# A change to a kernel

A Trainium2 kernel in Tile for eight cores. Each change is traced through the code before it is run; then its result is given, and at the end why.

## The inputs

From the reference program:

~~~python
kernel_name = 'mk_cond_seq_d1_seqx_r2_d9c5c8'
~~~

The reference program's inputs, by name, type and shape, before any split over the cores:

~~~text
x: bfloat16 [2, 2048, 512]
cond_1024: bfloat16 [2, 512]
L0_cond_Wc: bfloat16 [512, 3072]
L0_cond_bc: bfloat16 [3072]
L0_cond_Wq: bfloat16 [512, 512]
L0_cond_bq: bfloat16 [512]
L0_cond_Wk: bfloat16 [512, 512]
L0_cond_bk: bfloat16 [512]
L0_cond_Wv: bfloat16 [512, 512]
L0_cond_bv: bfloat16 [512]
L0_cond_Wo: bfloat16 [512, 512]
L0_cond_bo: bfloat16 [512]
L0_cond_W1: bfloat16 [512, 2048]
L0_cond_b1: bfloat16 [2048]
L0_cond_W2: bfloat16 [2048, 512]
L0_cond_b2: bfloat16 [512]
~~~

## The kernel

This version passes the check below.

~~~python
import contextlib
from concourse import bass, mybir
from concourse.libnrt import (
    TRN2_NUM_CORES_PER_NODE,
    PhysicalAddress,
    get_dma_mask_from_physical,
    logical_to_physical_core_id,
)
from concourse.kernels.custom_comms.operand import DstId, remote_transfer
BF = mybir.dt.bfloat16
F32 = mybir.dt.float32
ALU = mybir.AluOpType
AF = mybir.ActivationFunctionType
ET = mybir.EngineType
NODE = TRN2_NUM_CORES_PER_NODE
GROUPS = [list(range(8))]
S = 2048
H = 512
EPS = 1e-5
LMIN = 1e-26
LMAX = 1e30
BQ = [512, 512, 512, 256, 256]
SL = [0, 1, 2, 3, 3]
RO = [0, 0, 0, 0, 64]
BR = [n // 4 for n in BQ]
NQB = 5
NCH = 4
PLAIN = (0, 1, 2, 3, 4, 5, 8, 12, 13)
PSUM = bass.MemoryType.PSUM
def input_shard_spec():
    return {}
def _phys(arm, rank):
    node_id_4 = arm.node_id_4
    lg = arm.logical % NODE
    return logical_to_physical_core_id(lg - lg % 8 + rank, node_id_4 & 1, trn_type="TRN2")
def _pick(ps, pd, taken, n):
    free = get_dma_mask_from_physical(ps, pd) & ~taken
    mine = [e for e in range(16) if free >> e & 1][:n]
    assert len(mine) == n, (ps, pd, hex(free))
    return sum(1 << e for e in mine)
def kernel(tc, ins, outs):
    nc = tc.nc
    out = outs[0]
    ins = {k: v[(slice(None),) * len(v.shape)] for k, v in ins.items()}
    x = ins["x"].rearrange("b s f -> (b s) f")
    Wc, bc = ins["L0_cond_Wc"], ins["L0_cond_bc"]
    cond = ins["cond_1024"]
    Wq, Wk, Wv, Wo = (ins["L0_cond_W" + n] for n in "qkvo")
    bq, bk, bv, bo = (ins["L0_cond_b" + n] for n in "qkvo")
    W1, b1, W2, b2 = (ins["L0_cond_" + n] for n in ("W1", "b1", "W2", "b2"))
    pid = nc.sync.partition_id()
    bat = nc.sync.snap(pid // 4)
    grp = nc.sync.snap(pid % 4)
    es = contextlib.ExitStack()
    with es:
        es_r = es.enter_context(contextlib.ExitStack())
        es_m = contextlib.ExitStack()
        es_m.enter_context(tc.manual_schedule(engines={ET.PE, ET.Activation, ET.SP, ET.DVE, ET.Pool}))
        cst = es.enter_context(tc.tile_pool(name="cst", bufs=1))
        sm = es.enter_context(tc.tile_pool(name="sm", bufs=6))
        pp = es.enter_context(tc.tile_pool(name="pp", bufs=6))
        yp = es.enter_context(tc.tile_pool(name="yp", bufs=2))
        ps_s = es.enter_context(tc.tile_pool(name="ps_s", bufs=3, space=PSUM))
        ps_a = es.enter_context(tc.tile_pool(name="ps_a", bufs=1, space=PSUM))
        ps_m = es.enter_context(tc.tile_pool(name="ps_m", bufs=1, space=PSUM))
        early = contextlib.ExitStack()
        def T(shape, dt, name):
            return cst.tile(shape, dt, name=name)
        def mm(o, l, r, a, z, **kw):
            nc.tensor.matmul(o, l, r, start=a, stop=z, **kw)
        def bank(shape, dt):
            return ps_m.tile(shape, dt, name="ps")
        kT = [T([128, 512], BF, f"kT{c}") for c in range(NCH)]
        kS = [T([128, 512], BF, f"kS{c}") for c in range(NCH)]
        qT = [T([128, 512], BF, f"qT{c}") for c in range(NCH)]
        qS = [T([128, 512], BF, f"qS{c}") for c in range(NCH)]
        va = [T([128, 4, 4, 33], BF, f"va{c}") for c in range(NCH)]
        xnT = [T([128, 4, 512], BF, f"xnT{c}") for c in range(NCH)]
        wcgf = T([128, 16 * H], BF, "wcg")
        wcg = wcgf[:].rearrange("p (k n) -> p k n", k=4)
        wo = T([128, 4, H], BF, "wo")
        w1 = T([128, 4, 2048], BF, "w1")
        w2 = T([128, 16, H], BF, "w2")
        b1T = T([128, 16], BF, "b1T")
        bcT = T([128, 24], BF, "bcT")
        bcast = T([128, 4, H], BF, "bcast")
        xo = T([128, 4, H], BF, "xo")
        gath = [T([128, 8, H], BF, f"gath{q}") for q in range(3)]
        gath.append([wcgf[:, 2048 * i:2048 + 2048 * i].rearrange("p (a b) -> p a b", a=8) for i in range(2)])
        yall = T([128, 4, 4, 128], BF, "yall")
        bqkv = T([128, 3], BF, "bqkv")
        RL = T([128, 2 * NQB, 4, 2, 1], F32, "RL")
        flg = T([1, 8, 16], F32, "flg")
        nc.gpsimd.memset(RL[:], 1.0)
        onec = T([128, 1], F32, "onec")
        nc.gpsimd.memset(onec[:], 1.0)
        wmk = T([128, 4, 128], BF, "wmk")
        wmq = T([128, 4, 128], BF, "wmq")
        wmv = T([128, 4, 128], BF, "wmv")
        cT = T([128, 4], BF, "cT")
        xs = early.enter_context(tc.tile_pool(name="xs", bufs=16))
        ea = early.enter_context(tc.tile_pool(name="ea", bufs=1))
        xw = early.enter_context(tc.tile_pool(name="xw", bufs=4))
        wca = ea.tile([128, 4, 1024], BF, name="wca")
        wqkv = [ea.tile([128, 4, 128], BF, name=f"w{n}") for n in "qkv"]
        Wcv = Wc.rearrange("(k p) n -> p k n", p=128)
        bcv = bc.rearrange("(j p) -> p j", p=128)
        nc.scalar.dma_start(out=wca[:, :, 0:512], in_=Wcv[:, :, 0:512])
        tiny = T([128, 1], F32, "tiny")
        nc.vector.memset(tiny[:], 0.0)
        nc.scalar.activation(tiny[:], tiny[:], AF.Exp)
        xt = {}
        def load_x(t):
            xt[t] = xs.tile([128, H], BF, name="xx")
            nc.sync.dma_start(out=xt[t][:], in_=x[bass.ds(bat * S + t * 128, 128), :])
        def load_w(i, W):
            nc.sync.dma_start(out=wqkv[i][:], in_=W.rearrange("(k p) n -> p k n", p=128)[:, :, bass.ds(grp * 128, 128)])
        load_x(0)
        nc.sync.dma_start(out=cT[:], in_=cond[bass.ds(bat, 1), :].rearrange("o (k p) -> p (o k)", p=128))
        for t in range(1, 4):
            load_x(t)
        nc.sync.dma_start(out=wca[:, :, 512:1024], in_=Wcv[:, :, 512:1024])
        nc.sync.dma_start(out=bcT[:, 0:8], in_=bcv[:, 0:8])
        load_w(1, Wk)
        load_w(0, Wq)
        for i, bb in ((1, bk), (0, bq), (2, bv)):
            nc.sync.dma_start(out=bqkv[:, i:i + 1], in_=bb[bass.ds(grp * 128, 128)].unsqueeze(1))
        load_x(4)
        load_x(5)
        load_w(2, Wv)
        for t in range(6, 16):
            load_x(t)
        ident = T([128, 128], BF, "ident")
        nc.gpsimd.memset(ident[:], 0.0)
        nc.gpsimd.affine_select(out=ident[:], in_=ident[:], compare_op=ALU.not_equal, fill=1.0,
                                base=0, pattern=[[-1, 128]], channel_multiplier=1)
        mhalf = T([128, 4], F32, "mhalf")
        nc.gpsimd.memset(mhalf[:], -0.5)
        for c in range(NCH):
            nc.gpsimd.memset(va[c][:, :, :, 32:33], 1.0)
        warm = T([128, 512], BF, "warm")
        wps = [ps_a.tile([128, 512], F32, name="acc")]
        def warmup(n):
            ps = wps[0]
            for _ in range(n):
                mm(ps[:], warm[:, 0:128], warm[:], True, True)
        c6T = T([128, 24], F32, "c6T")
        def cond_cols(j0, j1, w, wo_):
            ps = bank([128, 512], F32)
            for j in range(j0, j1):
                for k in range(4):
                    mm(ps[:, j - j0:j - j0 + 1], w[:, k, j * 128 - wo_:(j + 1) * 128 - wo_], sT[:, k:k + 1], k == 0, k == 3)
            nc.vector.tensor_add(c6T[:, j0:j1], ps[:, 0:j1 - j0], bcT[:, j0:j1])
        def stats(src, mv, ro=slice(0, 128)):
            st = sm.tile([128, 6], F32, name="st")
            nc.vector.bn_stats(st[ro], src)
            nc.vector.bn_aggr(mv, st[ro])
        def rstd(mv, rs, n, ro=slice(0, 128)):
            ve = sm.tile([128, 4], F32, name="ve")
            nc.vector.tensor_scalar_add(ve[ro, 0:n], mv, EPS)
            nc.gpsimd.tensor_tensor(rs, ve[ro, 0:n], mhalf[ro, 0:n], op=ALU.pow)
        xnt = {}
        lnp = {}
        def ln_stats(p, i=None):
            if i != 1:
                lnp[p] = sm.tile([128, 4, 2], F32, name="mv"), sm.tile([128, 4], F32, name="rs")
            mv, rs = lnp[p]
            for t in range(2) if i is None else (i,):
                stats(xt[2 * p + t][:], mv[:, t])
            if i != 0:
                rstd(mv[:, 0:2, 1], rs[:, 0:2], 2)
        def ln_norm(p, e1):
            mv, rs = lnp[p]
            for i, eng in ((0, nc.vector), (1, e1)):
                xnt[2 * p + i] = xw.tile([128, H], BF, name="xn")
                eng.tensor_scalar(xnt[2 * p + i][:], xt[2 * p + i][:], mv[:, i, 0:1], rs[:, i:i + 1],
                                  op0=ALU.subtract, op1=ALU.mult)
        def transposes(pt, t0):
            for i in range(2):
                for k in range(4):
                    nc.tensor.transpose(pt[:, k, i * 128:(i + 1) * 128], xnt[t0 + i][:, k * 128:(k + 1) * 128], ident[:])
        nc.vector.memset(warm[:], 0.0)
        warmup(16)
        mv0 = sm.tile([128, 4, 2], F32, name="mv")
        rs0 = sm.tile([128, 4], F32, name="rs")
        lnp[0] = mv0, rs0
        stats(xt[0][:], mv0[:, 0])
        stats(xt[1][:], mv0[:, 1])
        rstd(mv0[:, 0:2, 1], rs0[:, 0:2], 2)
        ec = T([128, 4], F32, "ec")
        rc = T([128, 4], F32, "rc")
        sT = T([128, 4], BF, "sT")
        def silu_c():
            nc.scalar.activation(ec[:], cT[:], AF.Exp, scale=-1.0)
            nc.vector.tensor_scalar_add(ec[:], ec[:], 1.0)
            nc.vector.reciprocal(rc[:], ec[:])
            nc.vector.tensor_mul(sT[:], rc[:], cT[:])
        silu_c()
        stats(xt[2][:], mv0[:, 2])
        ln_norm(0, nc.vector)
        stats(xt[3][:], mv0[:, 3])
        rstd(mv0[:, 2:4, 1], rs0[:, 2:4], 2)
        lnp[1] = mv0[:, 2:4], rs0[:, 2:4]
        pt0 = ps_s.tile([128, 2, 4, 256], BF, name="sp")
        transposes(pt0[:, 0], 0)
        nc.scalar.activation(xnT[0][:, :, 0:256], pt0[:, 0], AF.Copy)
        cond_cols(0, 8, wca, 0)
        sc1 = T([128, 4], F32, "sc1")
        nc.vector.tensor_scalar_add(sc1[:], c6T[:, 4:8], 1.0)
        shb = T([128, 4], BF, "shb")
        nc.vector.tensor_copy(shb[:], c6T[:, 0:4])
        ln_norm(1, nc.vector)
        warmup(3)
        transposes(pt0[:, 1], 2)
        psb = bank([128, 512], F32)
        for i in (1, 0, 2):
            for k in range(4):
                mm(psb[:, i:i + 1], wqkv[i][:, k], shb[:, k:k + 1], k == 0, k == 3)
        cqkv = T([128, 3], F32, "cqkv")
        for k in range(4):
            nc.scalar.activation(wmq[:, k, 0:128], wqkv[0][:, k], AF.Copy, scale=sc1[:, k:k + 1])
        for k in range(4):
            nc.vector.tensor_scalar_mul(wmk[:, k, 0:128], wqkv[1][:, k], sc1[:, k:k + 1])
        nc.vector.tensor_copy(xnT[0][:, :, 256:512], pt0[:, 1])
        nc.vector.tensor_add(cqkv[:], psb[:, 0:3], bqkv[:])
        for k in range(4):
            nc.gpsimd.tensor_scalar_mul(wmv[:, k], wqkv[2][:, k], sc1[:, k:k + 1])
        def proj(ps, w, o, c):
            for k in range(4):
                mm(ps, w[:, k, o:o + 128], xnT[c][:, k], k == 0, k == 3)
        warmup(2)
        pkk = ps_s.tile([128, 2, 512], F32, name="sp")
        pkq = ps_s.tile([128, 2, 512], F32, name="sp")
        proj(pkk[:, 0], wmk, 0, 0)
        proj(pkq[:, 0], wmq, 0, 0)
        ln_stats(2, 0)
        nc.vector.tensor_scalar_add(kT[0][:], pkk[:, 0], cqkv[:, 1:2])
        ln_stats(2, 1)
        nc.scalar.activation(qT[0][:], pkq[:, 0], AF.Identity, bias=cqkv[:, 0:1])
        ln_norm(2, nc.vector)
        ln_stats(3)
        half = {}
        def v_proj(c, hf):
            if hf == 0:
                half["v"] = bank([128, 4, 128], F32)
            ps = half["v"]
            for t in range(2 * hf, 2 * hf + 2):
                for k in range(4):
                    mm(ps[:, t], xnT[c][:, k, t * 128:(t + 1) * 128], wmv[:, k], k == 0, k == 3)
            if hf:
                nc.vector.tensor_copy(va[c][:, :, :, 0:32], ps[:].rearrange("p t (h d) -> p t h d", h=4))
        def chunk_T(c, h):
            if c == 1 and h == 1:
                pt = ps_a.tile([128, 4, 256], BF, name="acc")
            else:
                pt = bank([128, 4, 256], BF)
            transposes(pt, c * 4 + 2 * h)
            nc.vector.tensor_copy(xnT[c][:, :, h * 256:(h + 1) * 256], pt[:])
        def dup(dst, src):
            nc.sync.dma_start(out=dst[64:128, :], in_=src[0:64, :])
            nc.sync.dma_start(out=dst[0:64, :], in_=src[64:128, :])
        def chunk_P(w, dst, dS, i, c, hf):
            if hf == 0:
                half["p"] = bank([128, 512], F32)
            ps = half["p"]
            for k in range(2 * hf, 2 * hf + 2):
                mm(ps[:], w[:, k], xnT[c][:, k], k == 0, k == 3)
            if hf:
                nc.vector.tensor_scalar_add(dst[c][:], ps[:], cqkv[:, i:i + 1])
                dup(dS[c], dst[c])
        def chunk_K(c, hf):
            chunk_P(wmk, kT, kS, 1, c, hf)
            if hf:
                load_gates(c)
        def chunk_Q(c, hf):
            chunk_P(wmq, qT, qS, 0, c, hf)
        segs = [(0, [0]), (0, [1]), (1, [0]), (0, [2]), (1, [1]), (0, [3]), (1, [2, 3])]
        segs += [(q, [0, 1, 2, 3]) for q in range(2, NQB)]
        seq = []
        for q, cs in segs:
            step = 1024 // BQ[q]
            kts = range(cs[0] * 4, cs[-1] * 4 + 4, step)
            for pr in range(2):
                seq += [(q, pr, kt, kt == kts[0], kt == kts[-1], (cs[0] > 0, cs[-1] == 3)) for kt in kts]
        NIT = len(seq)
        slots = {}
        ptl = {}
        accs = {}
        accS = [[T([128, 4, 2, 33], F32, f"accS{q}{p}") for p in range(2)] for q in range(2)]
        ys = {}
        def qk_mm(tiles, q, pr, kt, plain):
            n = BQ[q]
            nk = 512 // n
            def qcols(t, r):
                if n == 512:
                    return t[r:r + 32, :]
                return t[r:r + 32, :].rearrange("p (s u c) -> p u s c", u=2, c=64)[:, q - 3]
            for kk in range(nk):
                for odd in range(2):
                    k1 = kt + odd * nk + kk
                    own = (pr == 0) != bool(odd) or plain
                    base = pr * 64 if plain else odd * 64
                    k_, q_ = (kT, qT) if own else (kS, qS)
                    for h in range(2):
                        r = base + h * 32
                        mm(tiles[odd][:, h, kk * n:(kk + 1) * n], k_[k1 // 4][r:r + 32, (k1 % 4) * 128:(k1 % 4 + 1) * 128],
                           qcols(q_[SL[q]], r), True, True, tile_position=(r, 0))
        def emit_qk(j):
            q, pr, kt = seq[j][:3]
            tiles = [ps_s.tile([128, 2, 512], F32, name="sp") for _ in range(2)]
            qk_mm(tiles, q, pr, kt, j in PLAIN)
            slots[j] = tiles
        def emit_exp(j, i):
            p = pp.tile([128, 2, 512], BF, name="p")
            nc.scalar.activation(p[:], slots[j][i][:], AF.Exp, scale=1.0 / 32.0)
            ptl[j, i] = p
        def emit_pv(j):
            q, pr, kt0, first, last, (cont, fin) = seq[j]
            ns = BQ[q] // 128
            nk = 4 // ns
            if first:
                accs[0] = ps_a.tile([128, 512], F32, name="acc")
            acc = accs[0][:, 0:264].rearrange("p (s h d) -> p s h d", s=4, h=2)
            for i in range(2):
                p = ptl.pop((j, i))
                for kk in range(nk):
                    kt = kt0 + i * nk + kk
                    for h in range(2):
                        for s in range(ns):
                            mm(acc[:, s, h], p[:, h, (kk * ns + s) * 128:(kk * ns + s + 1) * 128], va[kt // 4][:, kt % 4, pr * 2 + h],
                               first and i == 0 and kk == 0 and h == 0 and s == 0, last and i == 1 and kk == nk - 1,
                               skip_group_check=True)
            if not last:
                return
            src = acc
            if not fin or cont:
                src = accS[q][pr]
                if cont:
                    nc.vector.tensor_add(src[:], acc, src[:])
                else:
                    nc.vector.tensor_copy(src[:], acc)
                if not fin:
                    return
            if q not in ys:
                ys[q] = yp.tile([128, 4, 4, 32], BF, name="y")
            y = ys[q]
            rl = RL[:, 2 * q + pr, 0:ns]
            nc.vector.reciprocal(rl, src[:, 0:ns, :, 32:33])
            nc.vector.tensor_mul(y[:, 0:ns, pr * 2:pr * 2 + 2], src[:, 0:ns, :, 0:32], rl.broadcast_to([128, ns, 2, 32]))
        st = {}
        def y_T(q):
            ns = BQ[q] // 128
            if q == NQB - 1:
                pt = ps_s.tile([128, 2, 8, 128], BF, name="sp")[:, 0, 0:4]
            else:
                pt = bank([128, 4, 128], BF)
            for s in range(ns):
                nc.tensor.transpose(pt[:, s], ys[q][:, s].rearrange("p h d -> p (h d)"), ident[:])
            yT = yp.tile([128, 512], BF, name="yT")
            nc.vector.tensor_scalar_add(yT[:, 0:BQ[q]].rearrange("p (s f) -> p s f", f=128), pt[:, 0:ns], cqkv[:, 2:3])
            exchange(q, yT)
        def exchange(q, yT):
            tcc = st["cc"]
            arr = tcc.sems[q]
            R = BR[q]
            for arm in tc.SwitchCoreId([ET.Pool], n=4 * NODE):
                rank = arm.logical % 8
                me = arm.pa.phys
                taken = 0
                trs = []
                for s in range(4):
                    pd = _phys(arm, rank // 4 * 4 + s)
                    m = _pick(me, pd, taken, 4)
                    taken |= m
                    pa = PhysicalAddress.from_phys(pd)
                    trs.append(remote_transfer(dst_ids=[DstId(rid=arm.pa.rid, pnc=pa.pnc)], dma_engine_mask=m,
                                               remote_sem=arr.sem, src=yT[:, s * R:(s + 1) * R], dst=yall[:, SL[q], rank % 4, RO[q]:RO[q] + R]))
                tcc.remote_dma_fused(trs)
            tcc.wait_inc(arr, 16, acquire=[yall[:, SL[q], :, RO[q]:RO[q] + R]])
        def gather(q, ot, h0, n, sem):
            tcc = st["cc"]
            g = gath[q][h0 // 256] if n == 256 else gath[q]
            arr = tcc.sems[sem]
            inc = tcc.remote_dma_broadcast_einops(g[:], ot, remote_sem=arr, repeat="R p f -> S p R f")
            tcc.wait_inc(arr, inc, acquire=[g[:]])
            for b in range(2):
                nc.sync.dma_start(out=out[b, q * 512:q * 512 + 512, h0:h0 + n].rearrange("(s p) f -> p s f", p=128),
                                  in_=g[:, b * 4:b * 4 + 4])
        def mlp(q):
            d = st.setdefault("d34", {}) if q >= 3 else {}
            wk = st["wk"]
            R = BR[q]
            sl = SL[q]
            ro = slice(RO[q], RO[q] + R)
            al = slice(0, RO[q] + R)
            def wo_mm(i, ps=None):
                if i == 0:
                    d["wops"] = bank([128, 512], F32) if ps is None else ps
                ps = d["wops"]
                st["open"] = i == 0
                if q == 4 and i == 0:
                    mm(ps[al], ident[:], xo[:, sl], True, False)
                for g in range(2 * i, 2 * i + 2):
                    mm(ps[al], yall[:, sl, g, al], wo[:, g], g == 0 and q < 4, g == 3)
                if i == 0:
                    return
                if q < 3:
                    d["x1"] = wk.tile([128, H], F32, name="x1")
                elif q == 3:
                    d["x1"] = T([128, H], F32, "x1l")
                if q < 4:
                    x1 = d["x1"]
                    nc.vector.tensor_add(x1[ro], ps[ro], xo[ro, sl])
                else:
                    x1 = ps
                mv = sm.tile([128, 4, 2], F32, name="mv")
                rs = sm.tile([128, 4], F32, name="rs")
                stats(x1[ro], mv[ro, 0], ro)
                rstd(mv[ro, 0:1, 1], rs[ro, 0:1], 1, ro)
                d["mv"] = mv, rs
            def norm2():
                x1, (mv, rs) = d["x1"] if q < 4 else d["wops"], d["mv"]
                if q < 4:
                    d["xn"] = wk.tile([128, H], BF, name="xn2")
                xn = d["xn"]
                nc.vector.tensor_scalar(xn[ro], x1[ro], mv[ro, 0, 0:1], rs[ro, 0:1], op0=ALU.subtract, op1=ALU.mult)
            def add_b2():
                x1 = d["x1"]
                nc.vector.tensor_add(x1[ro], (x1 if q < 4 else d["wops"])[ro], gbias[ro, 1])
            d["add_b2"] = add_b2
            def tr():
                xn = d["xn"]
                if q == NQB - 1:
                    pts = [ps_s.tile([128, 2, 8, 128], BF, name="sp") for _ in range(2)]
                    pt = [pts[k % 2][:, 0, k // 2, al] for k in range(4)]
                else:
                    pt_ = bank([128, 4, 128], BF)
                    pt = [pt_[:, k, al] for k in range(4)]
                for k in range(4):
                    nc.tensor.transpose(pt[k], xn[al, k * 128:(k + 1) * 128], ident[al, al])
                if q == NQB - 1:
                    xm = d["xm"] = [wk.tile([128, 128], BF, name=f"xm{k}")[:, 0:R] for k in range(4)]
                else:
                    xm_ = wk.tile([128, 4, 128], BF, name="xm")
                    xm = d["xm"] = [xm_[:, k, 0:R] for k in range(4)]
                for k in range(4):
                    if q == NQB - 1 and k % 2:
                        nc.scalar.activation(xm[k], pt[k][:, ro], AF.Identity, scale=st["sc2"][:, k:k + 1], bias=c6T[:, 12 + k:13 + k])
                        continue
                    nc.vector.tensor_scalar(xm[k], pt[k][:, ro], st["sc2"][:, k:k + 1], c6T[:, 12 + k:13 + k], op0=ALU.mult, op1=ALU.add)
                if q < 4:
                    d["hb"] = wk.tile([128, 16, 128], F32, name="hb")
            def w1_mm(i, ph=None):
                m4 = i // 2
                if i % 2 == 0:
                    d["ph"] = bank([128, 4, 128], F32) if ph is None else ph.rearrange("p (m t) -> p m t", m=4)
                ph = d["ph"]
                st["open"] = i % 2 == 0
                for mmi in range(2 * (i % 2), 2 * (i % 2) + 2):
                    m = m4 * 4 + mmi
                    for k in range(4):
                        mm(ph[:, mmi, 0:R], w1[:, k, m * 128:(m + 1) * 128], d["xm"][k], k == 0, k == 3)
                if i % 2 == 0:
                    return
                nc.vector.tensor_tensor(d["hb"][:, m4 * 4:m4 * 4 + 4, ro], ph[:, :, 0:R],
                                        b1T[:, m4 * 4:m4 * 4 + 4].unsqueeze(2).broadcast_to([128, 4, R]), op=ALU.add)
            def gelu(a, z):
                if "hT" not in d:
                    d["hT"] = wk.tile([128, 16, 128], BF, name="hT")
                nc.scalar.activation(d["hT"][:, a:z, ro], d["hb"][:, a:z, ro], AF.Gelu)
            def w2_mm(i, n, po=None):
                if i == 0:
                    d["po"] = bank([128, 512], F32) if po is None else po
                st["open"] = i < n - 1
                for m in range(16 * i // n, 16 * (i + 1) // n):
                    mm(d["po"][:], d["hT"][:, m], w2[:, m], m == 0, m == 15)
                if i == n - 1:
                    ot = wk.tile([128, H], BF, name="ot")
                    nc.vector.tensor_add(ot[:], d["po"][:], d["x1"][:])
                    glist.append((q, ot[:]))
            def w2_tail(hf):
                c = slice(hf * 256, hf * 256 + 256)
                po = ps_s.tile([128, 2, 512], F32, name="sp")
                for m in range(16):
                    mm(po[:, 0, 0:256], d["hT"][:, m], w2[:, m, c], m == 0, m == 15)
                ot = wk.tile([128, 256], BF, name=f"ot{hf}")
                nc.vector.tensor_add(ot[:], po[:, 0, 0:256], d["x1"][:, c])
                gather(3, ot[:], hf * 256, 256, NQB + 3 + hf)
            st["w2_tail"] = w2_tail
            return wo_mm, tr, w1_mm, gelu, w2_mm, norm2, d["add_b2"]
        wl = {}
        out_rows = out[:, :, :].rearrange("b s f -> (b s) f")
        W1v = W1.rearrange("(k p) n -> p k n", p=128)
        W2v = W2.rearrange("(k p) n -> p k n", p=128)
        def load_gates(i):
            if i == 0:
                nc.sync.dma_start(out=wcg[:, :, 0:1024], in_=Wcv[:, :, 1024:2048])
            elif i == 1:
                nc.sync.dma_start(out=wcg[:, :, 1024:2048], in_=Wcv[:, :, 2048:3072])
                nc.sync.dma_start(out=bcT[:, 8:24], in_=bcv[:, 8:24])
                for i_, src in enumerate((bc[1024:1536], bc[2560:3072], bo, b2)):
                    nc.sync.dma_start(out=bcast[:, i_], in_=src.unsqueeze(0).broadcast_to([128, H]))
            elif i == 2:
                nc.sync.dma_start(out=wo[:], in_=Wo.rearrange("(k p) n -> p k n", p=128))
                nc.sync.dma_start(out=w1[:, :, 0:1024], in_=W1v[:, :, 0:1024])
            else:
                for q in range(4):
                    nc.sync.dma_start(out=xo[:, q], in_=x[bass.ds(bat * S + q * 512 + grp * 128, 128), :])
                nc.sync.dma_start(out=b1T[:], in_=b1.rearrange("(j p) -> p j", p=128))
                nc.sync.dma_start(out=w1[:, :, 1024:2048], in_=W1v[:, :, 1024:2048])
        def load_w2():
            for a in range(2):
                nc.sync.dma_start(out=w2[:, a * 8:a * 8 + 8], in_=W2v[:, a * 8:a * 8 + 8])
        gb = T([128, 2, H], BF, "gb")
        gbias = T([128, 2, H], BF, "gbias")
        sTb = T([128, 4, 128], BF, "sTb")
        nc.gpsimd.tensor_copy(sTb[:], sT[:].unsqueeze(2).broadcast_to([128, 4, 128]))
        def cond2():
            cond_cols(12, 20, wcg, 1024)
            sc2 = st["sc2"] = T([128, 4], F32, "sc2")
            nc.vector.tensor_scalar_add(sc2[:], c6T[:, 16:20], 1.0)
        def gate(i, hf):
            c0 = (0, 1536)[i]
            if hf == 0:
                half["g"] = bank([128, 512], F32)
            ps = half["g"]
            for k in range(2 * hf, 2 * hf + 2):
                mm(ps[:], sTb[:, k], wcg[:, k, c0:c0 + H], k == 0, k == 3)
            if hf == 0:
                return
            nc.vector.tensor_add(gb[:, i], ps[:], bcast[:, i])
            nc.vector.tensor_mul(gbias[:, i], gb[:, i], bcast[:, 2 + i])
        def scale_wo(k):
            nc.vector.tensor_mul(wo[:, k], wo[:, k], gb[:, 0])
        def add_xo(q):
            nc.vector.tensor_add(xo[:, q], xo[:, q], gbias[:, 0])
        def scale_w2(a):
            nc.vector.tensor_mul(w2[:, a], w2[:, a], gb[:, 1])
        forced = {}
        def at(it, fn, *a):
            forced.setdefault(it, []).append((fn, a))
        at(0, chunk_T, 1, 0)
        at(0, chunk_T, 1, 1)
        at(1, chunk_K, 1, 0)
        at(1, chunk_K, 1, 1)
        for it, fn, *a in ((2, v_proj, 1), (4, chunk_Q, 1), (6, chunk_T, 2), (8, chunk_K, 2), (10, v_proj, 2),
                           (12, chunk_T, 3), (14, chunk_K, 3), (16, v_proj, 3), (18, gate, 0), (20, gate, 1),
                           (22, chunk_Q, 2), (26, chunk_Q, 3)):
            at(it, fn, *a, 0)
            at(it + 1, fn, *a, 1)
        at(11, load_w2)
        at(25, y_T, 0)
        at(24, cond2)
        for k in range(4):
            at(20 + k, scale_wo, k)
        for q in range(4):
            at(21 + q, add_xo, q)
        for k in range(16):
            at(22 + k, scale_w2, k)
        pend = []
        def bg(start, gap, cost, fn, *a):
            pend.append((start, gap, cost, fn, a))
        def open_late():
            early.close()
            st["wk"] = es.enter_context(tc.tile_pool(name="wk", bufs=2))
            st["cc"] = es_m.enter_context(tc.collective(replica_groups=GROUPS, shared_outs=[yall[:], flg[:]] + [g[:] for g in gath[:-1] + gath[-1]], sems=2 * NQB + 2))
        ms = {}
        def add_mlp(q, start):
            def first():
                ms[q] = mlp(q)
                ms[q][0](0)
            bg(start, 1, 0.53, first)
            bg(0, 0, 0.53, lambda: ms[q][0](1))
            bg(0, 1, 0.0, lambda: ms[q][5]())
            bg(0, 1, 0.3, lambda: ms[q][1]())
            for m4 in range(8):
                if m4 == 6:
                    bg(0, 0, 0.0, lambda: ms[q][6]())
                bg(0, 1 if m4 == 0 else 0, 0.53 if q < 3 else 0.3, lambda m4=m4: ms[q][2](m4))
            def last():
                for q_ in (0, 1):
                    ms[q_][3](0, 8)
                    ms[q_][3](8, 16)
                for i in range(8):
                    ms[0][4](i, 8)
            if q == 1:
                bg(0, 1, 1.0, last)
                for i in range(8):
                    bg(0, 1 if i == 0 else 0, 0.53, lambda i=i: ms[1][4](i, 8))
        add_mlp(0, 28)
        add_mlp(1, 36)
        add_mlp(2, 51)
        add_mlp(3, 59)
        emit_qk(0)
        dup(kS[0], kT[0])
        dup(qS[0], qT[0])
        load_gates(0)
        v_proj(0, 0)
        v_proj(0, 1)
        ln_norm(3, nc.vector)
        after = {2: [(ln_stats, 4)], 3: [(ln_norm, 4), (ln_stats, 5)], 4: [(ln_norm, 5)],
                 6: [(ln_stats, 6)], 7: [(ln_norm, 6)], 10: [(ln_stats, 7)], 11: [(ln_norm, 7)]}
        glist = []
        def try_g(j):
            if glist and not (ylist and j >= min(ylist[0][0], 64) - 4):
                q, ot = glist.pop(0)
                gather(q, ot, 0, H, NQB + q)
        ylist = [(33, 1), (49, 2), (57, 3)]
        def try_y(j):
            if ylist and j >= ylist[0][0] and not st.get("open"):
                y_T(ylist.pop(0)[1])
                return 0.3
            return 0.0
        def check_range():
            rl = RL[:].rearrange("p a b c o -> p (a b c o)")
            n = 2 * NQB * 8
            g1 = T([128, n], F32, "g1")
            nc.vector.tensor_scalar(g1[:], rl, 1.0 / LMAX, None, op0=ALU.is_ge)
            g2 = T([128, n], F32, "g2")
            nc.vector.scalar_tensor_tensor(g2[:], rl, 1.0 / LMIN, g1[:], op0=ALU.is_le, op1=ALU.mult)
            g3 = sm.tile([128, 1], F32, name="g3")
            nc.vector.tensor_reduce(g3[:], g2[:], axis=mybir.AxisListType.X, op=ALU.add)
            st["g3"] = g3, n
        def check_send():
            g3, n = st["g3"]
            pf = st["pf"] = ps_s.tile([128, 2, 512], F32, name="sp")
            mm(pf[0:1, 0, 0:1], g3[:], onec[:], True, True)
        def check_bcast():
            pf = st["pf"]
            fs = T([1, 16], F32, "fs")
            nc.vector.tensor_copy(fs[:], pf[0:1, 0, 0:1].broadcast_to([1, 16]))
            tcc = st["cc"]
            arr = tcc.sems[2 * NQB + 1]
            inc = tcc.remote_dma_broadcast_einops(flg[:], fs[:], remote_sem=arr, repeat="R p f -> S p R f")
            tcc.wait_inc(arr, inc, acquire=[flg[:]])
        def check_read():
            n = st["g3"][1]
            tot = T([1, 1], F32, "tot")
            nc.vector.tensor_reduce(tot[:], flg[:, :, 0], axis=mybir.AxisListType.X, op=ALU.add)
            flag = st["flag"] = T([1, 1], mybir.dt.int32, "flag")
            nc.vector.tensor_scalar(flag[:], tot[:], 8.0 * 128 * n, None, op0=ALU.not_equal)
        def dummy(j, cols):
            while cols < (1150 if j > 24 else 700):
                mm(accs[0][:, 264:512], warm[:, 0:128], warm[:, 0:248], False, False, skip_group_check=True)
                cols += 248
        cols_of = {chunk_T: 1024, chunk_K: 1024, chunk_Q: 1024, v_proj: 1024, gate: 1024, y_T: 512}
        last_it = -10
        spent = 0.0
        def run_one(j):
            nonlocal last_it, spent
            _, _, cost, fn, a = pend.pop(0)
            fn(*a)
            last_it = j
            spent += cost
            return cost
        for j in range(NIT + 1):
            if j < NIT:
                emit_exp(j, 0)
            if j + 1 < NIT:
                emit_qk(j + 1)
            if j < NIT:
                emit_exp(j, 1)
            spent = max(spent - (1.05 if j < 58 else 1.5), -0.2)
            work = 0.0
            if st.get("open") and pend and pend[0][1] == 0 and spent < 0.35:
                work += run_one(j)
            fcols = sum(cols_of.get(fn, 0) for fn, _ in forced.get(j, ()))
            if 1 <= j < NIT and seq[j - 1][4]:
                ready = pend and j >= pend[0][0] and j - last_it >= pend[0][1] and spent < 0.35
                dummy(j - 1, fcols + (work + (pend[0][2] if ready else 0)) * 1930)
            if j >= 1:
                emit_pv(j - 1)
            for fn, a in forced.get(j, ()):
                fn(*a)
            for fn, p in after.get(j, ()):
                if fn is ln_norm:
                    fn(p, nc.gpsimd if p > 3 else nc.vector)
                else:
                    fn(p)
            if j == 24:
                open_late()
            try_g(j)
            y_ = try_y(j)
            work += y_
            spent += y_
            while pend and j >= pend[0][0] and j - last_it >= pend[0][1] and spent < 0.35:
                work += run_one(j)
                y_ = try_y(j)
                work += y_
                spent += y_
            if 0 < j < NIT and not seq[j - 1][4]:
                dummy(j - 1, fcols + work * 1930)
        y_T(NQB - 1)
        check_range()
        nc.scalar.activation(tiny[:], tiny[:], AF.Gelu)
        for i in range(4):
            ms[2][3](4 * i, 4 * i + 4)
        po2 = ps_a.tile([128, 512], F32, name="acc")
        for i in range(2):
            ms[2][4](i, 8, po2)
        for _, _, _, fn, a in pend:
            fn(*a)
        ms[3][3](0, 8)
        ms[3][3](8, 16)
        wo_mm, tr, w1_mm, gelu, w2_mm, norm2, add_b2 = mlp(NQB - 1)
        for i in range(2, 4):
            ms[2][4](i, 8)
        wo_mm(0)
        wo_mm(1)
        for i in range(4, 7):
            ms[2][4](i, 8)
        norm2()
        ms[2][4](7, 8)
        while glist:
            q, ot = glist.pop(0)
            gather(q, ot, 0, H, NQB + q)
        check_send()
        wps[0] = po2
        tr()
        add_b2()
        check_bcast()
        warmup(2)
        for m4 in range(4):
            ph = ps_s.tile([128, 2, 512], F32, name="sp")[:, 0]
            w1_mm(2 * m4, ph)
            w1_mm(2 * m4 + 1)
        for m4 in range(4):
            gelu(m4 * 4, m4 * 4 + 4)
        w2_tail = st["w2_tail"]
        w2_tail(0)
        w2_tail(1)
        check_read()
        es_m.close()
        def slow_path():
            wk = st["wk"]
            X = mybir.AxisListType.X
            wca2 = gath[0][:].rearrange("p a b -> p (a b)").rearrange("p (k n) -> p k n", k=4)
            ybuf = [gath[1][:].rearrange("p a b -> p (a b)"), gath[2][:].rearrange("p a b -> p (a b)")]
            nc.sync.dma_start(out=wcg, in_=Wcv[:, :, 1024:3072])
            nc.sync.dma_start(out=wca2, in_=Wcv[:, :, 0:1024])
            nc.sync.dma_start(out=bcT[:, 0:24], in_=bcv[:, 0:24])
            nc.sync.dma_start(out=wo[:], in_=Wo.rearrange("(k p) n -> p k n", p=128))
            nc.sync.dma_start(out=w2[:], in_=W2v)
            cv = T([128, 4], F32, "cv")
            pbuf = xo[:, 0:4].rearrange("p a (b c) -> p (a b) c", c=128)
            pT = yall[:, 0:4].rearrange("p a b c -> p (a b) c")
            qt = T([128, 128], BF, "qt")
            with tc.For_i(0, 2, 1) as b:
                nc.sync.dma_start(out=cT[:], in_=cond[bass.ds(b, 1), :].rearrange("o (k p) -> p (o k)", p=128))
                silu_c()
                cond_cols(0, 8, wca2, 0)
                cond_cols(12, 20, wcg, 1024)
                nc.vector.tensor_scalar_add(sc1[:], c6T[:, 4:8], 1.0)
                nc.vector.tensor_scalar_add(st["sc2"][:], c6T[:, 16:20], 1.0)
                nc.vector.tensor_copy(shb[:], c6T[:, 0:4])
                nc.vector.tensor_copy(sTb[:], sT[:].unsqueeze(2).broadcast_to([128, 4, 128]))
                for i, c0 in enumerate((0, 1536)):
                    ps = bank([128, 512], F32)
                    for k in range(4):
                        mm(ps[:], sTb[:, k], wcg[:, k, c0:c0 + H], k == 0, k == 3)
                    nc.vector.tensor_add(gb[:, i], ps[:], bcast[:, i])
                for c in range(NCH):
                    with tc.For_i(0, 4, 1) as t:
                        xx = wk.tile([128, H], BF, name="ot")
                        nc.sync.dma_start(out=xx[:], in_=x[bass.ds(b * S + c * 512 + t * 128, 128), :])
                        mv = sm.tile([128, 4, 2], F32, name="mv")
                        rs = sm.tile([128, 4], F32, name="rs")
                        stats(xx[:], mv[:, 0])
                        rstd(mv[:, 0:1, 1], rs[:, 0:1], 1)
                        xn = wk.tile([128, H], BF, name="xn2")
                        nc.vector.tensor_scalar(xn[:], xx[:], mv[:, 0, 0:1], rs[:, 0:1], op0=ALU.subtract, op1=ALU.mult)
                        pt = bank([128, 4, 128], BF)
                        for k in range(4):
                            nc.tensor.transpose(pt[:, k], xn[:, k * 128:(k + 1) * 128], ident[:])
                        nc.vector.tensor_copy(xnT[c][:, :, bass.ds(t * 128, 128)], pt[:])
                with tc.For_i(0, 4, 1) as g:
                    for i, (W, bb, w) in enumerate(((Wq, bq, wmq), (Wk, bk, wmk), (Wv, bv, wmv))):
                        nc.sync.dma_start(out=w[:], in_=W.rearrange("(k p) n -> p k n", p=128)[:, :, bass.ds(g * 128, 128)])
                        nc.sync.dma_start(out=bqkv[:, i:i + 1], in_=bb[bass.ds(g * 128, 128)].unsqueeze(1))
                    psb2 = bank([128, 512], F32)
                    for i, w in enumerate((wmq, wmk, wmv)):
                        for k in range(4):
                            mm(psb2[:, i:i + 1], w[:, k], shb[:, k:k + 1], k == 0, k == 3)
                    nc.vector.tensor_add(cqkv[:], psb2[:, 0:3], bqkv[:])
                    nc.vector.tensor_copy(cv[:, bass.ds(g, 1)], cqkv[:, 2:3])
                    for w in (wmq, wmk, wmv):
                        for k in range(4):
                            nc.vector.tensor_scalar_mul(w[:, k], w[:, k], sc1[:, k:k + 1])
                    for c in range(NCH):
                        for w, dst, i in ((wmk, kT, 1), (wmq, qT, 0)):
                            ps = bank([128, 512], F32)
                            proj(ps[:], w, 0, c)
                            nc.vector.tensor_scalar_add(dst[c][:], ps[:], cqkv[:, i:i + 1])
                        ps = bank([128, 4, 128], F32)
                        for t in range(4):
                            for k in range(4):
                                mm(ps[:, t], xnT[c][:, k, t * 128:(t + 1) * 128], wmv[:, k], k == 0, k == 3)
                        nc.vector.tensor_copy(va[c][:, :, :, 0:32], ps[:].rearrange("p t (h d) -> p t h d", h=4))
                    for c in range(NCH):
                        with tc.For_i(0, 4, 1) as t:
                            nc.vector.tensor_copy(qt[:], qT[c][:, bass.ds(t * 128, 128)])
                            for h in range(4):
                                r = h * 32
                                sps = [ps_s.tile([128, 2, 512], F32, name="sp") for _ in range(2)]
                                for j in range(4):
                                    mm(sps[j // 2][:, j % 2], qt[r:r + 32, :], kT[j][r:r + 32, :],
                                       True, True, tile_position=(r, 0))
                                m2 = sm.tile([128, 4], F32, name="m2")
                                for j in range(2):
                                    nc.vector.reduce_max(m2[:, j:j + 1], sps[j][:].rearrange("p a b -> p (a b)"), axis=X)
                                nc.vector.tensor_tensor(m2[:, 2:3], m2[:, 0:1], m2[:, 1:2], op=ALU.max)
                                nc.vector.tensor_scalar_mul(m2[:, 3:4], m2[:, 2:3], -1.0 / 32.0)
                                for j in range(2):
                                    nc.scalar.activation(pbuf[:, j * 8:j * 8 + 8], sps[j][:].rearrange("p a (c d) -> p (a c) d", d=128),
                                                         AF.Exp, scale=1.0 / 32.0, bias=m2[:, 3:4])
                                for j in range(2):
                                    pt = bank([128, 8, 128], BF)
                                    for kt in range(8):
                                        nc.tensor.transpose(pt[:, kt], pbuf[:, j * 8 + kt], ident[:])
                                    nc.vector.tensor_copy(pT[:, j * 8:j * 8 + 8], pt[:])
                                acc = ps_a.tile([128, 512], F32, name="acc")
                                for kt in range(16):
                                    mm(acc[:, 0:33], pT[:, kt], va[kt // 4][:, kt % 4, h], kt == 0, kt == 15)
                                rl = sm.tile([128, 1], F32, name="rlf")
                                nc.vector.reciprocal(rl[:], acc[:, 32:33])
                                nc.vector.tensor_scalar_mul(
                                    ybuf[c // 2][:, bass.ds(t * 512 + g * 128 + ((c % 2) * 2048 + h * 32), 32)],
                                    acc[:, 0:32], rl[:])
                for hf in range(2):
                    with tc.For_i(0, 8, 1) as t:
                        xx = wk.tile([128, H], BF, name="ot")
                        nc.sync.dma_start(out=xx[:], in_=x[bass.ds(b * S + hf * 1024 + t * 128, 128), :])
                        yc = wk.tile([128, H], BF, name="xn2")
                        nc.vector.tensor_copy(yc[:], ybuf[hf][:, bass.ds(t * 512, 512)])
                        pt = bank([128, 4, 128], BF)
                        for k in range(4):
                            nc.tensor.transpose(pt[:, k], yc[:, k * 128:(k + 1) * 128], ident[:])
                        xm = wk.tile([128, 4, 128], BF, name="xm")
                        for k in range(4):
                            nc.vector.tensor_scalar_add(xm[:, k], pt[:, k], cv[:, k:k + 1])
                        ps = bank([128, 512], F32)
                        for k in range(4):
                            mm(ps[:], xm[:, k], wo[:, k], k == 0, k == 3)
                        x1 = wk.tile([128, H], F32, name="x1")
                        nc.vector.tensor_add(x1[:], ps[:], bcast[:, 2])
                        nc.vector.tensor_mul(x1[:], x1[:], gb[:, 0])
                        nc.vector.tensor_add(x1[:], x1[:], xx[:])
                        mv = sm.tile([128, 4, 2], F32, name="mv")
                        rs = sm.tile([128, 4], F32, name="rs")
                        stats(x1[:], mv[:, 0])
                        rstd(mv[:, 0:1, 1], rs[:, 0:1], 1)
                        xn = wk.tile([128, H], BF, name="xn2")
                        nc.vector.tensor_scalar(xn[:], x1[:], mv[:, 0, 0:1], rs[:, 0:1], op0=ALU.subtract, op1=ALU.mult)
                        pt = bank([128, 4, 128], BF)
                        for k in range(4):
                            nc.tensor.transpose(pt[:, k], xn[:, k * 128:(k + 1) * 128], ident[:])
                        xm = wk.tile([128, 4, 128], BF, name="xm")
                        for k in range(4):
                            nc.vector.tensor_scalar(xm[:, k], pt[:, k], st["sc2"][:, k:k + 1], c6T[:, 12 + k:13 + k],
                                                    op0=ALU.mult, op1=ALU.add)
                        hb = wk.tile([128, 16, 128], F32, name="hb")
                        for m4 in range(4):
                            ph = bank([128, 4, 128], F32)
                            for i in range(4):
                                for k in range(4):
                                    m = m4 * 4 + i
                                    mm(ph[:, i], w1[:, k, m * 128:(m + 1) * 128], xm[:, k], k == 0, k == 3)
                            nc.vector.tensor_tensor(hb[:, m4 * 4:m4 * 4 + 4], ph[:],
                                                    b1T[:, m4 * 4:m4 * 4 + 4].unsqueeze(2).broadcast_to([128, 4, 128]), op=ALU.add)
                        hT = wk.tile([128, 16, 128], BF, name="hT")
                        nc.scalar.activation(hT[:], hb[:], AF.Gelu)
                        po = bank([128, 512], F32)
                        for m in range(16):
                            mm(po[:], hT[:, m], w2[:, m], m == 0, m == 15)
                        o1 = wk.tile([128, H], F32, name="x1")
                        nc.vector.tensor_add(o1[:], po[:], bcast[:, 3])
                        nc.vector.tensor_mul(o1[:], o1[:], gb[:, 1])
                        ot = wk.tile([128, H], BF, name="ot")
                        nc.vector.tensor_add(ot[:], o1[:], x1[:])
                        nc.sync.dma_start(out=out_rows[bass.ds(b * S + hf * 1024 + t * 128, 128), :], in_=ot[:])
        rv = nc.values_load(st["flag"][0:1, 0:1], min_val=0, max_val=1)
        with tc.If(rv != 0):
            slow_path()
~~~

## The check

Each version is built for the chip and then run in the instruction-level simulator with its race detector on. The run must end, and the outputs must be finite and agree with the reference within bounds. A version can fail by a data race, a semaphore race, a deadlock, NaN or inf, wrong values, a read of memory that it has not written, or a refusal by the build. The simulator fills memory that was never written with NaN and refuses most reads of bytes that still belong to an earlier tile. Tile gives a tile its slot at its first write; tiles of one tag take their slots in the order in which the code first writes them, while other ready work may be reordered; a deadlock over slots is found when the kernel is built. The race detector takes semaphore waits and drains, with what follows from them, as order. Queue order serves between TensorE's matmuls and transposes, except in the row-tile case below; on another engine it does not order a compute instruction's write after an earlier compute instruction's read, whatever the distance. It also counts as data races, when nothing orders them, two engines on one PSUM bank and 32-partition quadrant, reads included; two matmuls from different row tiles of one tiling mode into one bank and quadrant; and two Pool instructions in which different Q7 cores both read or both write the same 16 partitions, the cores being counted from each operand's start partition. A wait on an engine's compute instruction covers its earlier compute instructions. Most reads of SBUF or PSUM bytes last written under another tensor's name are refused, padding included.

## Change 1, to the kernel above

~~~diff
--- before.py
+++ after.py
@@ -238,7 +238,6 @@
         ln_stats(2, 1)
         nc.scalar.activation(qT[0][:], pkq[:, 0], AF.Identity, bias=cqkv[:, 0:1])
         ln_norm(2, nc.vector)
-        ln_stats(3)
         half = {}
         def v_proj(c, hf):
             if hf == 0:
@@ -247,10 +246,12 @@
             for t in range(2 * hf, 2 * hf + 2):
                 for k in range(4):
                     mm(ps[:, t], xnT[c][:, k, t * 128:(t + 1) * 128], wmv[:, k], k == 0, k == 3)
-            if hf:
-                nc.vector.tensor_copy(va[c][:, :, :, 0:32], ps[:].rearrange("p t (h d) -> p t h d", h=4))
+            if hf and c:
+                v_evict(c)
+        def v_evict(c):
+            nc.vector.tensor_copy(va[c][:, :, :, 0:32], half["v"][:].rearrange("p t (h d) -> p t h d", h=4))
         def chunk_T(c, h):
-            if c == 1 and h == 1:
+            if c == 1 and h == 0:
                 pt = ps_a.tile([128, 4, 256], BF, name="acc")
             else:
                 pt = bank([128, 4, 256], BF)
@@ -387,7 +388,11 @@
                 nc.sync.dma_start(out=out[b, q * 512:q * 512 + 512, h0:h0 + n].rearrange("(s p) f -> p s f", p=128),
                                   in_=g[:, b * 4:b * 4 + 4])
         def mlp(q):
-            d = st.setdefault("d34", {}) if q >= 3 else {}
+            d = {}
+            if q == 3:
+                st["d34"] = d
+            elif q == 4:
+                d = {k: st["d34"][k] for k in ("x1", "xn", "hb")}
             wk = st["wk"]
             R = BR[q]
             sl = SL[q]
@@ -423,6 +428,11 @@
                 if q < 4:
                     d["xn"] = wk.tile([128, H], BF, name="xn2")
                 xn = d["xn"]
+                if q == 4:
+                    nb = sm.tile([128, 4], F32, name="ve")
+                    nc.vector.tensor_scalar(nb[ro, 0:1], mv[ro, 0, 0:1], rs[ro, 0:1], -1.0, op0=ALU.mult, op1=ALU.mult)
+                    nc.scalar.activation(xn[ro], x1[ro], AF.Identity, scale=rs[ro, 0:1], bias=nb[ro, 0:1])
+                    return
                 nc.vector.tensor_scalar(xn[ro], x1[ro], mv[ro, 0, 0:1], rs[ro, 0:1], op0=ALU.subtract, op1=ALU.mult)
             def add_b2():
                 x1 = d["x1"]
@@ -487,7 +497,7 @@
                 nc.vector.tensor_add(ot[:], po[:, 0, 0:256], d["x1"][:, c])
                 gather(3, ot[:], hf * 256, 256, NQB + 3 + hf)
             st["w2_tail"] = w2_tail
-            return wo_mm, tr, w1_mm, gelu, w2_mm, norm2, d["add_b2"]
+            return wo_mm, tr, w1_mm, gelu, w2_mm, norm2, d["add_b2"], d
         wl = {}
         out_rows = out[:, :, :].rearrange("b s f -> (b s) f")
         W1v = W1.rearrange("(k p) n -> p k n", p=128)
@@ -539,11 +549,12 @@
         forced = {}
         def at(it, fn, *a):
             forced.setdefault(it, []).append((fn, a))
-        at(0, chunk_T, 1, 0)
-        at(0, chunk_T, 1, 1)
-        at(1, chunk_K, 1, 0)
-        at(1, chunk_K, 1, 1)
-        for it, fn, *a in ((2, v_proj, 1), (4, chunk_Q, 1), (6, chunk_T, 2), (8, chunk_K, 2), (10, v_proj, 2),
+        at(1, chunk_T, 1, 1)
+        at(2, chunk_K, 1, 0)
+        at(2, chunk_K, 1, 1)
+        at(3, v_proj, 1, 0)
+        at(3, v_proj, 1, 1)
+        for it, fn, *a in ((4, chunk_Q, 1), (6, chunk_T, 2), (8, chunk_K, 2), (10, v_proj, 2),
                            (12, chunk_T, 3), (14, chunk_K, 3), (16, v_proj, 3), (18, gate, 0), (20, gate, 1),
                            (22, chunk_Q, 2), (26, chunk_Q, 3)):
             at(it, fn, *a, 0)
@@ -597,6 +608,10 @@
         load_gates(0)
         v_proj(0, 0)
         v_proj(0, 1)
+        ln_stats(3, 0)
+        chunk_T(1, 0)
+        ln_stats(3, 1)
+        v_evict(0)
         ln_norm(3, nc.vector)
         after = {2: [(ln_stats, 4)], 3: [(ln_norm, 4), (ln_stats, 5)], 4: [(ln_norm, 5)],
                  6: [(ln_stats, 6)], 7: [(ln_norm, 6)], 10: [(ln_stats, 7)], 11: [(ln_norm, 7)]}
@@ -640,7 +655,7 @@
             flag = st["flag"] = T([1, 1], mybir.dt.int32, "flag")
             nc.vector.tensor_scalar(flag[:], tot[:], 8.0 * 128 * n, None, op0=ALU.not_equal)
         def dummy(j, cols):
-            while cols < (1150 if j > 24 else 700):
+            while cols < (1150 if j > 24 or j < 2 else 700):
                 mm(accs[0][:, 264:512], warm[:, 0:128], warm[:, 0:248], False, False, skip_group_check=True)
                 cols += 248
         cols_of = {chunk_T: 1024, chunk_K: 1024, chunk_Q: 1024, v_proj: 1024, gate: 1024, y_T: 512}
@@ -660,7 +675,7 @@
                 emit_qk(j + 1)
             if j < NIT:
                 emit_exp(j, 1)
-            spent = max(spent - (1.05 if j < 58 else 1.5), -0.2)
+            spent = max(spent - (1.05 if j < 58 else 2.0), -0.2)
             work = 0.0
             if st.get("open") and pend and pend[0][1] == 0 and spent < 0.35:
                 work += run_one(j)
@@ -696,15 +711,9 @@
         for i in range(4):
             ms[2][3](4 * i, 4 * i + 4)
         po2 = ps_a.tile([128, 512], F32, name="acc")
-        for i in range(2):
+        wo_mm, tr, w1_mm, gelu, w2_mm, norm2, add_b2, d4 = mlp(NQB - 1)
+        for i in range(4):
             ms[2][4](i, 8, po2)
-        for _, _, _, fn, a in pend:
-            fn(*a)
-        ms[3][3](0, 8)
-        ms[3][3](8, 16)
-        wo_mm, tr, w1_mm, gelu, w2_mm, norm2, add_b2 = mlp(NQB - 1)
-        for i in range(2, 4):
-            ms[2][4](i, 8)
         wo_mm(0)
         wo_mm(1)
         for i in range(4, 7):
@@ -715,6 +724,11 @@
             q, ot = glist.pop(0)
             gather(q, ot, 0, H, NQB + q)
         check_send()
+        for _, _, _, fn, a in pend:
+            fn(*a)
+        ms[3][3](0, 8)
+        ms[3][3](8, 16)
+        d4["hT"] = st["d34"]["hT"]
         wps[0] = po2
         tr()
         add_b2()
~~~

### Trace

**Step 1. The hunks.**
- `ln_stats(3)` before `half = {}` goes; it returns as `ln_stats(3, 0)` and `ln_stats(3, 1)` after `v_proj(0, 1)` (sm tags `mv`, `rs`, `st`, `ve`).
- `v_proj` evicts only for `c != 0`; `v_evict(0)` is called by hand, on `half["v"]` in `ps_m`.
- `chunk_T` takes the `ps_a` bank for (1, 0) instead of (1, 1), and (1, 0) moves before the loop.
- `mlp` has its own `d` for q=4, with `x1`, `xn`, `hb` copied from `st["d34"]`; it also returns `d`.
- `norm2` for q=4 goes to ScalarE, with a new `nb` in tag `ve`.
- `forced`: `chunk_T(1, 1)` at 1, `chunk_K(1)` at 2, `v_proj(1)` at 3.
- `dummy` threshold for j < 2; the `spent` decrement becomes 2.0 from j=58.
- Tail: `mlp(NQB - 1)` comes earlier, `ms[2][4]` runs 0..3 on `po2`, and the `pend` flush with `ms[3][3]` moves after `check_send()`; `d4["hT"]` is set there.

**Step 2. Split statistics.** Does `ln_stats(3, 1)` find its tiles? With i=0, `if i != 1` makes `lnp[3]` and no `rstd` runs; with i=1 the same pair is taken and `rstd(mv[:, 0:2, 1], ...)` covers both columns. `ln_norm(3, ...)` follows. Sound.

**Step 3. Early PSUM.** `v_proj(0, *)` leaves its `ps_m` tile unevicted while `chunk_T(1, 0)` runs. That call takes `ps_a`, whose earlier tile `wps[0]` was last written by `warmup(2)`. It reads `xnt[4]` and `xnt[5]`, written by `ln_norm(2, ...)`. Then `v_evict(0)` reads `half["v"]`, still the chunk 0 tile. The next `ps_m` tile is `chunk_T(1, 1)` at j=1, after that read in code order. The next `acc` tile is in `emit_pv(0)` at j=1, after the copy out of `pt`. Slots turn over without a cycle.

**Step 4. Are chunk 1's operands ready?** `seq[0..3]` use chunk 0. `seq[4]` is (0, pr 0, kt 4), emitted at j=3 by `emit_qk(j + 1)`; `chunk_K(1, 1)` ran at j=2. `seq[6]` needs `kS[1]`, emitted at j=5. `emit_pv(4)` at j=5 needs `va[1]`, written at j=3. `emit_pv(0)` needs `va[0]`, evicted before the loop. `xw` has four buffers: `xnt[8]` and `xnt[9]` at j=3 reuse the slots of 4 and 5, read before the loop; `xnt[10]` and `xnt[11]` at j=4 reuse 6 and 7, read at j=1. All in place.

**Step 5. `dummy` for small j.** `dummy(0)` at j=1 runs after `emit_pv(0)`, since `seq[0]` is not last; `dummy(1)` at j=2 runs before `emit_pv(1)`, with `accs[0]` already made. Columns 264 to 511 only. More of the same matmuls.

**Step 6. `norm2` on ScalarE.** The input is `wops` rows 64:128 in PSUM, the output bf16 SBUF, and scale and bias are [64, 1] SBUF columns. ScalarE may read PSUM, and scale*x+bias equals (x-mean)*rs. `nb` is written over `ro` before use. Legal and equal in value.

**Step 7. What is in `pend` when the loop ends?** `NIT` = 6·4 + 8 + 16 + 8 + 8 = 64, so j runs 0..64. Each pass first sets `spent` to max(spent − step, −0.2).
- q=2 starts at 51: A0, A1 (to 0.86). 52 `norm2`, 53 `tr`. 54 w0, w1 (0.86). 55 w2, w3 (0.87). 56 w4 at about 0.35, a rounding edge.
- If w5 is not taken at 56, then 57 runs w5 and `y_T(3)` (0.63), and 58 runs add_b2, w6, w7. If it is taken, 57 runs `y_T(3)`, add_b2 and w6, and 58 runs w7. Both finish at 58.
- q=3 starts at 59 from −0.2: `wo_mm(0)` 0.33, `wo_mm(1)` 0.86. 60: `norm2` (gap 1 stops `tr`). 61: `tr`, 0.1 (gap 1 stops w0). 62: w0 0.1, w1 0.4, stop. 63: w2, w3. 64: w4, w5.

The change from 1.5 to 2.0 alters nothing here, as either step reaches the −0.2 floor. Left in `pend`: q=3's `add_b2`, `w1_mm(6)` and `w1_mm(7)`. No `ps_m` group is open, because `w1_mm(5)` evicted.

**Step 8. The early `mlp(4)`.** Do the keys `x1`, `xn`, `hb` exist in `st["d34"]`? `wo_mm(1)` ran at 59, `norm2` at 60, `tr` at 61. They do, so there is no KeyError. `hT` comes from `ms[3][3]` in the flush and is assigned to `d4` before `gelu`; `w2_tail` closes over `d4`.

**Step 9. The single `ps_m` buffer through the tail.** `ps_m` has `bufs=1` and one tag, `ps`. `wo_mm(0)` of q=4 runs `d["wops"] = bank([128, 512], F32)`. Who reads it? `stats` in `wo_mm(1)`, the ScalarE `activation` in `norm2`, and `add_b2`: `(x1 if q < 4 else d["wops"])[ro]`. That last call still stands after `tr()`.

The flush now lies between them. It calls q=3's `add_b2`, then `w1_mm(6)`, which with i even and `ph` None does `d["ph"] = bank([128, 4, 128], F32)`. Its first matmul needs the only `ps_m` slot, still held by `wops` until q=4's `add_b2` has read it.

Can that `add_b2` go first? It is a VectorE instruction, and `manual_schedule` names all five engines including `ET.DVE`, so VectorE keeps the written order. Before it in that order stands `w1_mm(7)`'s `nc.vector.tensor_tensor(d["hb"]...)`, which reads `ph`. So:
- `w1_mm(6)` on TensorE waits for the release of `wops`;
- the release waits for `add_b2` of q=4 on VectorE;
- that waits behind the `hb` add of `w1_mm(7)`;
- which waits for the matmuls into `ph`.

A closed cycle. `tr()` of q=4 also stands behind it on TensorE. Before the change the flush preceded `wo_mm(0)`, so no `ps_m` tile was requested between `wops` and its last read: q=4's `tr` and `w1_mm` take `ps_s` tiles.

**Step 10. Remaining tail places.** `ms[2][4](i, 8, po2)` for i = 0..3 binds `po` only at i=0; later calls use the stored one, and `po2` in `ps_a` does not touch `ps_m`. `check_send` takes `ps_s`. `wps[0] = po2` follows its evacuation at `ms[2][4](7, 8)`, and `warmup(2)` after it only overwrites. Nothing else of note.

**Step 11. Weighing.** The early-loop rearrangement holds in slots and data. The fault is the `pend` flush inside the life of `wops`: two matmul halves are certainly left in `pend`, whichever way the rounding at j=56 falls, and the first asks for the one `ps_m` slot while its holder's last reader is queued behind it. It depends on no timing. How strictly `manual_schedule` keeps VectorE order is not printed; its name and engine list support that order. The forecast is a slot deadlock, found when the kernel is built.

Verdict before the run: it deadlocks (chance of passing: 4 in 100).

### Result

The version deadlocked.

~~~text
concourse.bass_interp.DeadlockException: Deadlock detected!
Tile ps_5704 (needed by I-5705, InstMatmult from kernel.py::70) is waiting for a slot of tag 'ps' (without tag= or offset=, a tile's tag is its name) of pool 'ps_m' (bufs=1); all of that tag's slots are held by ps_5670.
If the tiles on a line above must be live at the same time, raise bufs= for their tag or give some of them another tag.
Core 0, ins I-5706, InstMatmult from kernel.py::70 deadlocked waiting for instruction I-5705, InstMatmult from kernel.py::70 to start in instruction I-5706
Core 0, ins I-5707, InstMatmult from kernel.py::70 deadlocked waiting for instruction I-5706, InstMatmult from kernel.py::70 to start in instruction I-5707
Core 0, ins I-5712, InstMatmult from kernel.py::70 deadlocked waiting for instruction I-5711, InstMatmult from concourse/kernels/
~~~

## Trying a fix

Step 9 found this fault: ps_5704, needed by I-5705, is `ph` of q=3's `w1_mm(6)`; ps_5670 is `wops`, holding the single `ps_m` slot. The repair tried here puts `wops`'s last reader, `add_b2()`, before the flush. The final message line is cut.

~~~diff
--- before.py
+++ after.py
@@ -725,4 +725,5 @@
             gather(q, ot, 0, H, NQB + q)
         check_send()
+        add_b2()
         for _, _, _, fn, a in pend:
             fn(*a)
@@ -732,5 +733,4 @@
         wps[0] = po2
         tr()
-        add_b2()
         check_bcast()
         warmup(2)
~~~

All readers of `wops` now precede the flush: `stats`, the ScalarE `activation` and `add_b2`. None waits for `ph`, so the slot frees and `w1_mm(6)` can start. The two `add_b2` calls write rows 64:128 and 0:64 of `x1l`, so their exchange is harmless. No tile is added; `ps_s` still holds `pf` and two `pts` in three slots. The remaining risk is a race or deadlock elsewhere that the first fault hid. Chance of passing: 88 in 100.

The patched version passed the check.

The run confirms that moving `add_b2()` ahead of the flush ends the deadlock and bares no second fault; it was not run on a chip. The patch cures the fault and keeps the whole change. With one `ps_m` slot, the matmuls of the flushed `w1_mm(6)` cannot start until `norm2` and `add_b2()` have read `wops`. An untested alternative is a `ps_s` tile for the flushed `w1_mm(6)`, through its `ph` argument, which its entry in `pend` does not pass.

## Why change 1 failed

The rule that decides is that a tile keeps its slot until its last use, and `ps_m` has `bufs=1` with one tag, so that use must not wait, through data or engine order, for work that needs another `ps` tile. It comes from the code and the build's message. In the kernel before the change the flush stood before `wo_mm(0)`, which protected these lines.

On a chip. The build stops while the instructions are being ordered, so no program exists and nothing reaches a chip.

The trace in hindsight. Step 9 decided it, with step 7 showing that `w1_mm(6)` and `w1_mm(7)` are left for the flush. NIT recounts to 64, and the walk from 51 to 64 gives the same remainder.

Step 9 rested on VectorE keeping the written order, as step 11 says. Both runs agree with that: moving the written place of `add_b2()` ahead of the flush was enough for the patched version to pass. That result also bears out the other hunks of the change as they stand together, though none was tested alone.

To carry over. When a block that takes tiles from a single-buffer PSUM tag is moved, look for a tile of that tag that is still awaiting a reader written after the block. If that reader must wait, through data or engine order, for work in the block that needs the slot, nothing can proceed.
